# A change to a kernel

A Trainium2 kernel in Tile for eight cores. Each change is traced through the code before it is run; then its result is given, and at the end why.

## The inputs

From the reference program:

~~~python
kernel_name = 'mk_macaron_d1_jaxref_r8_b13800'
_drawn_inputs = setup_float32
def setup_float32(seed: int=0):
    np.random.seed(seed)
    _w = jnp.asarray
    def _L0_attn_setup():
        import math
        import jax, jax.numpy as jnp
        import numpy as np
        HEADS = 16
        key = jax.random.key(0)
        k1, k2, k3, k4, k5 = jax.random.split(key, 5)
        B, S, D = (2, 256, 128)
        return {'x': jax.random.normal(k1, (B, S, D), dtype=jnp.float32), 'Wqkv': jax.random.normal(k2, (3 * D, D), dtype=jnp.float32) * (1.0 / math.sqrt(D)), 'bqkv': jax.random.normal(k3, (3 * D,), dtype=jnp.float32) * 0.02, 'Wo': jax.random.normal(k4, (D, D), dtype=jnp.float32) * (1.0 / math.sqrt(D)), 'bo': jax.random.normal(k5, (D,), dtype=jnp.float32) * 0.02}
    _L0_attn_in = _L0_attn_setup()
    def _L0_ffn_setup():
        import jax, jax.numpy as jnp
        import numpy as np
        D_MODEL = 128
        D_MLP = 512
        N_EXPERTS = 8
        TOP_K = 2
        BATCH = 1
        POS = 256
        key = jax.random.key(0)
        k0, k1, k2, k3, k4 = jax.random.split(key, 5)
        s = 0.02
        x = jax.random.normal(k0, (BATCH, POS, D_MODEL), jnp.float32)
        W_gate = jax.random.normal(k1, (D_MODEL, N_EXPERTS), jnp.float32) * s
        We_gate = jax.random.normal(k2, (N_EXPERTS, D_MODEL, D_MLP), jnp.float32) * s
        We_in = jax.random.normal(k3, (N_EXPERTS, D_MODEL, D_MLP), jnp.float32) * s
        We_out = jax.random.normal(k4, (N_EXPERTS, D_MLP, D_MODEL), jnp.float32) * s
        return {'x': x, 'W_gate': W_gate, 'We_gate': We_gate, 'We_in': We_in, 'We_out': We_out}
    _L0_ffn_in = _L0_ffn_setup()
    _d = {'L0_attn_x': _L0_attn_in['x'], 'L0_attn_Wqkv': _L0_attn_in['Wqkv'], 'L0_attn_bqkv': _L0_attn_in['bqkv'], 'L0_attn_Wo': _L0_attn_in['Wo'], 'L0_attn_bo': _L0_attn_in['bo'], 'L0_ffn_W_gate': _L0_ffn_in['W_gate'], 'L0_ffn_We_gate': _L0_ffn_in['We_gate'], 'L0_ffn_We_in': _L0_ffn_in['We_in'], 'L0_ffn_We_out': _L0_ffn_in['We_out']}
    _x0 = _d['L0_attn_x']
    _d['L0_attn_x'] = jax.random.normal(jax.random.fold_in(jax.random.key(0), 1), (4, 512, 128), dtype=_x0.dtype)
    del _x0
    return _d
def setup_float32(seed=0):
    import zlib
    import numpy as np
    out = dict(_drawn_inputs(seed))
    spreads = {}
    factors = {'L0_attn_bqkv': 5.671,
     'L0_attn_bo': 2.837,
     'L0_ffn_W_gate': 8.0,
     'L0_ffn_We_gate': 7.041,
     'L0_ffn_We_in': 7.02,
     'L0_ffn_We_out': 7.017}
    for name, (base, spread) in spreads.items():
        noise = np.random.default_rng([zlib.crc32(name.encode()), seed]).standard_normal(out[name].shape)
        drawn = base * np.exp(spread * noise) if base else spread * noise
        out[name] = jnp.asarray(drawn.astype(out[name].dtype))
    for name, factor in factors.items():
        out[name] = (out[name] * factor).astype(out[name].dtype)
    return out
def setup_inputs():
    return {k: jnp.asarray(v).astype(jnp.bfloat16) for k, v in setup_float32(0).items()}
~~~

## The kernel

This version passes the check below.

~~~python
import concourse.bass as bass
import concourse.tile as tile
from concourse import mybir
from concourse.masks import make_identity
BF = mybir.dt.bfloat16
HF = mybir.dt.float16
F32 = mybir.dt.float32
ALU = mybir.AluOpType
ACT = mybir.ActivationFunctionType
SC = 1.0 / 16.0
RS8 = float(8 ** -0.5)
KIND = {}
for n in range(2):
    for t in range(2):
        for e in (1, 4, 6):
            KIND[n, t, e] = "P"
LOOK = 80.0
LEAD = 6000.0
def input_shard_spec():
    return {"L0_attn_x": (("core_a", "core_b"), "hbm", None)}
class Op:
    def __init__(self, eng, dur, deps, fn, alloc=0, frees=(), table=None, name="", bank=None):
        self.eng, self.dur, self.fn, self.alloc, self.frees = eng, dur, fn, alloc, list(frees)
        self.deps = [d for d in deps if d is not None]
        self.table, self.name, self.bank = table, name, bank
        self.lead = name == "post(1, 0)"
        self.succ, self.tail, self.start, self.end = [], 0.0, None, None
RING = (2, 3, 4, 5, 6, 7)
PAIRS = (4, 6)
def plan(ops):
    for o in ops:
        for d in o.deps:
            d.succ.append(o)
    for o in reversed(ops):
        o.tail = o.dur + max([s.tail + (60 if s.eng == o.eng else 190) for s in o.succ], default=LEAD if o.lead else 0.0)
    users = {}
    for o in ops:
        for a in o.frees:
            users[a] = users.get(a, 0) + 1
    free = {b: 0.0 for b in RING}
    engt = {}
    cur = {"ACT": "silu"}
    todo = list(ops)
    order = []
    while todo:
        cand = []
        for o in todo:
            if any(d.end is None for d in o.deps):
                continue
            r = max([d.end + (60 if d.eng == o.eng else 190) for d in o.deps], default=0.0)
            bk = None
            if o.alloc == 1:
                if not free:
                    continue
                bk = min(free, key=lambda b: free[b])
                r = max(r, free[bk])
            elif o.alloc == 2:
                prs = [(max(free[b], free[b + 1]), b) for b in PAIRS if b in free and b + 1 in free]
                if not prs:
                    continue
                t, bk = min(prs)
                r = max(r, t)
            s = max(r, engt.get(o.eng, 0.0))
            if o.table and cur["ACT"] != o.table:
                s += 1283
            cand.append((s, o, bk))
        first = min(cand, key=lambda c: c[0])
        s, o, bk = max((c for c in cand if c[1].eng == first[1].eng and c[0] <= first[0] + LOOK), key=lambda c: c[1].tail)
        o.start, o.end = s, s + o.dur
        if o.alloc:
            o.bank = bk
            for b in range(bk, bk + o.alloc):
                del free[b]
        if o.table:
            cur["ACT"] = o.table
        engt[o.eng] = o.end
        for a in o.frees:
            users[a] -= 1
            if users[a] == 0:
                for b in range(a.bank, a.bank + a.alloc):
                    free[b] = o.end + 190
        order.append(o)
        todo.remove(o)
    order.sort(key=lambda o: (o.start, o.end))
    return order
def build(env):
    ops = []
    E = env
    def add(eng, dur, deps, fn, *a, **k):
        alloc, frees, table, name = k.pop("alloc", 0), k.pop("frees", ()), k.pop("table", None), k.pop("name", "")
        o = Op(eng, dur, deps, None, alloc, frees, table, name)
        o.fn = (lambda: getattr(E, fn)(o, *a))
        ops.append(o)
        return o
    xld = [add("DMAx%d" % t, 2300 + 150 * t, [], "nop", name="ldx") for t in range(2)]
    gld = add("DMAg", 2700, [], "nop", name="ldg")
    wld = [add("DMAw%d" % e, 3200 + 1180 * (e + 1), [], "nop", name=f"ldw{e}") for e in range(8)]
    cld = add("DMAc", 3200 + 1180 * 6.5, [], "nop", name="ldc")
    c0 = add("POOL", 900, [], "nop", name="ident")
    def ln_t(key, deps, cpeng="DVE"):
        a = add("DVE", 210, deps, "bn", key, name=f"bn{key}")
        b = add("DVE", 85, [a], "aggr", key, name=f"ag{key}")
        b = add("DVE", 75, [b], "ve", key, name=f"ve{key}")
        c = add("POOL", 505, [b], "rstd", key, name=f"rs{key}")
        d = add("DVE", 230, [c], "norm", key, name=f"h{key}")
        e = add("PE", 60, [d, c0], "hT", key, alloc=1, name=f"T{key}")
        return add(cpeng, 135 if cpeng == "DVE" else 165, [e], "hTc_" + cpeng, key, e, frees=[e], name=f"hTc{key}")
    def ffn(n, t, deps, acc_dep):
        key = (n, t)
        hT = ln_t(key, deps)
        lg = add("PE", 40, [hT, gld], "lg", key, alloc=1, name=f"lg{key}")
        mx = add("DVE", 80, [lg], "mx", key, lg, name=f"mx{key}")
        bs = add("DVE", 75, [mx], "bs", key, name=f"bs{key}")
        m2 = add("DVE", 130, [mx], "m2", key, lg, frees=[lg], name=f"m2{key}")
        th = add("ACT", 70, [bs], "th", key, lg, frees=[lg], name=f"th{key}")
        w = add("DVE", 80, [th, m2], "w", key, name=f"w{key}")
        hw = []
        for f in range(2):
            wb = add("PE", 230, [w], "wb", key, f, alloc=1, name=f"wb{key}{f}")
            hw.append(add("DVE", 600, [wb], "hw", key, f, wb, frees=[wb], name=f"hw{key}{f}"))
        y = acc_dep
        sil = []
        for e in range(8):
            wd = wld[e] if n == 0 else None
            g = add("PE", 230, [hT, wd], "g", key, e, alloc=1, name=f"g{key}{e}")
            h = add("PE", 230, [hw[e // 4], wd], "h", key, e, alloc=1, name=f"h{key}{e}")
            kind = KIND.get((n, t, e))
            if kind == "T":
                tt = add("ACT", 478, [g], "tanhg", key, e, g, name=f"tg{key}{e}")
                s = add("DVE", 602, [tt], "sg", key, e, g, frees=[g], name=f"sg{key}{e}")
            else:
                s = add("ACT", 478, [g], "silu", key, e, g, frees=[g], table="silu", name=f"s{key}{e}")
                sil.append(s)
            if kind in ("P", "E"):
                hc = add("ACT", 478, [h], "hcp", key, e, h, frees=[h], name=f"hc{key}{e}")
                m = add("POOL" if kind == "P" else "DVE", 1150 if kind == "P" else 340, [s, hc], "mul2", key, e, name=f"m{key}{e}")
            else:
                m = add("DVE", 602, [s, h], "mul", key, e, h, frees=[h], name=f"m{key}{e}")
            y = add("PE", 230, [m, y], "y", key, e, name=f"y{key}{e}")
        p = add("DVE", 210, [y], "post", key, name=f"post{key}")
        return p, sil, hT
    def attn(t, x1, acc_dep, consts, exp_after):
        key = ("a", t)
        hT = ln_t(key, [x1])
        tr = {}
        for qk in (1, 0):
            q = add("PE", 130, [hT, consts], "qk", key, qk, alloc=1, name=f"qk{key}{qk}")
            ce = "ACT" if t == 0 else "DVE"
            qc = add(ce, 165 if ce == "ACT" else 200, [q], "qkc", key, qk, q, ce, frees=[q], name=f"qc{key}{qk}")
            tr[qk] = add("DVE", 602, [qc], "qkT", key, qk, name=f"tr{key}{qk}")
        v = add("PE", 450, [hT, consts], "v", key, alloc=1, name=f"v{key}")
        vc = add("DVE", 210, [v], "vc", key, v, frees=[v], name=f"vc{key}")
        o, exps = acc_dep, []
        for c in range(4):
            es = []
            for hh in range(2):
                sc = add("PE", 225, [tr[0], tr[1]], "sc", key, c, hh, alloc=2, name=f"sc{key}{c}{hh}")
                es.append(add("ACT", 904, [sc] + exp_after, "exp", key, c, hh, sc, frees=[sc], table="exp", name=f"ex{key}{c}{hh}"))
            exps += es
            o = add("PE", 240, es + [vc, o], "av", key, c, name=f"av{key}{c}")
        ot = add("DVE", 600, [o], "Ot", key, name=f"Ot{key}")
        rc = add("DVE", 170, [ot], "rc", key, name=f"rc{key}")
        vl = add("DVE", 205, [rc], "vals", key, name=f"vl{key}")
        vt = add("PE", 60, [vl], "vT", key, alloc=1, name=f"vT{key}")
        vtc = add("DVE", 135, [vt], "vTc", key, vt, frees=[vt], name=f"vTc{key}")
        po = add("PE", 130, [vtc], "po", key, alloc=1, name=f"po{key}")
        x2 = add("DVE", 210, [po], "x2", key, po, frees=[po], name=f"x2{key}")
        return x2, ot, exps
    f1 = [ffn(0, t, [xld[t]], None) for t in range(2)]
    ct = add("PE", 300, [cld, c0], "ct", alloc=1, name="ct")
    cc = add("DVE", 700, [ct], "cc", ct, frees=[ct], name="cc")
    sils = f1[0][1][-1:] + f1[1][1][-1:]
    a0 = attn(0, f1[0][0], f1[0][0], cc, sils)
    a1 = attn(1, f1[1][0], f1[1][0], cc, sils)
    f2 = [ffn(1, 0, [a0[0]], a0[1]), ffn(1, 1, [a1[0]], a1[1])]
    return ops
class Emit:
    def __init__(self, tc, ins, pools):
        self.tc, self.nc = tc, tc.nc
        self.cp, self.wp, self.dp, pp = pools
        nc, cp = self.nc, self.cp
        self.ps = pp.tile([128, 8, 512], F32, name="ps")
        x_d = ins["L0_attn_x"]
        self.x_in = cp.tile([128, 2, 128], BF, name="x_in")
        xv = x_d.rearrange("o (t p) d -> p (o t) d", p=128)
        nc.sync.dma_start(out=self.x_in[:, 0, :], in_=xv[:, 0, :])
        nc.scalar.dma_start(out=self.x_in[:, 1, :], in_=xv[:, 1, :])
        self.wgate = cp.tile([128, 8], BF, name="wgate")
        nc.scalar.dma_start(out=self.wgate[:], in_=ins["L0_ffn_W_gate"][:, :])
        self.wg, self.wi, self.we = [], [], []
        wqkv_d, bqkv_d = ins["L0_attn_Wqkv"], ins["L0_attn_bqkv"]
        self.wqkv_n = cp.tile([128, 4, 128], BF, name="wqkv_n")
        self.brow = cp.tile([1, 512], BF, name="brow")
        for e0, n in ((0, 1), (1, 1), (2, 2), (4, 2), (6, 2)):
            if e0 == 6:
                nc.sync.dma_start(out=self.wqkv_n[:, 0:3, :], in_=wqkv_d.rearrange("(c p) d -> p c d", p=128))
                nc.sync.dma_start(out=self.wqkv_n[:, 3, :], in_=ins["L0_attn_Wo"][:, :])
                nc.sync.dma_start(out=self.brow[:, 0:384], in_=bqkv_d[:].unsqueeze(0))
                nc.sync.dma_start(out=self.brow[:, 384:512], in_=ins["L0_attn_bo"][:].unsqueeze(0))
            for lst, key, nm in ((self.wg, "L0_ffn_We_gate", "wg"), (self.wi, "L0_ffn_We_in", "wi"), (self.we, "L0_ffn_We_out", "we")):
                src = ins[key]
                if nm == "we":
                    t = cp.tile([128, n, 4, 128], BF, name=f"{nm}{e0}")
                    nc.sync.dma_start(out=t[:], in_=src[e0:e0 + n].rearrange("e (p c) d -> p e c d", c=4))
                else:
                    t = cp.tile([128, n, 512], BF, name=f"{nm}{e0}")
                    nc.sync.dma_start(out=t[:], in_=src[e0:e0 + n].rearrange("e p m -> p e m"))
                lst += [t[:, i] for i in range(n)]
        self.idh = cp.tile([128, 128], HF, name="idh")
        make_identity(nc, self.idh[:])
        self.mhalf = cp.tile([128, 1], F32, name="mhalf")
        nc.vector.memset(self.mhalf[:], -0.5)
        warm = cp.tile([128, 1], F32, name="warm")
        nc.scalar.activation(warm[:], self.mhalf[:], ACT.Silu)
        self.dum = cp.tile([128, 512], BF, name="dum")
        nc.vector.memset(self.dum[:], 0.0)
        for i in range(9):
            nc.tensor.matmul(self.ps[:, 7, :], lhsT=self.dum[:, 0:128], rhs=self.dum[:], start=True, stop=True)
        self.ones = cp.tile([1, 128], BF, name="ones")
        nc.vector.memset(self.ones[:], 1.0)
        self.wqk9 = cp.tile([128, 2, 16, 9], BF, name="wqk9")
        self.b9 = cp.tile([1, 2, 16, 9], BF, name="b9")
        self.wv = cp.tile([128, 16, 8], BF, name="wv")
        self.woT = cp.tile([128, 128], BF, name="woT")
        self.bv = cp.tile([128, 4, 8], BF, name="bv")
        self.idb = cp.tile([128, 128], BF, name="idb")
        self.vp = [cp.tile([128, 4, 4, 32], BF, name=f"vp{t}") for t in range(2)]
        self.qkp = [cp.tile([128, 2, 16, 32], BF, name=f"qkp{t}") for t in range(2)]
        nc.gpsimd.tensor_copy(self.idb[:], self.idh[:])
        self.x1 = cp.tile([128, 2, 128], F32, name="x1")
        self.x2_ = cp.tile([128, 2, 128], F32, name="x2")
        self.x3 = cp.tile([128, 2, 128], BF, name="x3")
        self.d = {}
    def late_consts(self):
        nc = self.nc
        nc.gpsimd.memset(self.wqk9[:], 0.0)
        nc.gpsimd.memset(self.b9[:, 0], 0.0)
        nc.gpsimd.memset(self.b9[:, 1], 1.0)
        for t in range(2):
            nc.gpsimd.memset(self.qkp[t][:].bitcast(F32), 0.0)
            nc.gpsimd.memset(self.vp[t][:].bitcast(F32), 0.0)
            nc.gpsimd.memset(self.vp[t][:, :, :, 8:9], 1.0)
    def bank(self, o, n=512):
        return self.ps[:, o.bank, 0:n]
    def src(self, key):
        n, t = key
        return (self.x_in if n == 0 else self.x1 if n == "a" else self.x2_)[:, t, :]
    def nm(self, key):
        return f"{key[0]}{key[1]}"
    def til(self, pool, shape, dt, base, key, sub="", **k):
        r = pool.tile(shape, dt, tag=base, name=base, **k)
        self.d[(base, key, sub)] = r
        return r
    def nop(self, o):
        pass
    def bn(self, o, key):
        self.nc.vector.bn_stats(self.til(self.wp, [128, 6], F32, "st", key)[:], self.src(key))
    def aggr(self, o, key):
        self.nc.vector.bn_aggr(self.til(self.wp, [128, 2], F32, "mv", key)[:], self.d["st", key, ""][:])
    def ve(self, o, key):
        self.nc.vector.tensor_scalar_add(self.til(self.wp, [128, 1], F32, "ve", key)[:], self.d["mv", key, ""][:, 1:2], 1e-5)
    def rstd(self, o, key):
        self.nc.gpsimd.tensor_tensor(self.til(self.wp, [128, 1], F32, "rs", key)[:], self.d["ve", key, ""][:], self.mhalf[:], op=ALU.pow)
    def norm(self, o, key):
        h = self.til(self.wp, [128, 128], HF, "h", key)
        self.nc.vector.tensor_scalar(h[:], self.src(key), self.d["mv", key, ""][:, 0:1], self.d["rs", key, ""][:], op0=ALU.subtract, op1=ALU.mult)
    def hT(self, o, key):
        self.nc.tensor.transpose(self.bank(o).bitcast(HF)[:, 0:128], self.d["h", key, ""][:], self.idh[:])
    def hTc_DVE(self, o, key, e):
        self.nc.vector.tensor_copy(self.til(self.wp, [128, 128], HF, "hT", key, bufs=6)[:], self.bank(e).bitcast(HF)[:, 0:128])
    def lg(self, o, key):
        self.nc.tensor.matmul(self.bank(o, 8), lhsT=self.d["hT", key, ""][:], rhs=self.wgate[:], start=True, stop=True)
    def mx(self, o, key, lg):
        self.nc.vector.max(self.til(self.wp, [128, 8], F32, "mx", key)[:], self.bank(lg, 8))
    def bs(self, o, key):
        mx = self.d["mx", key, ""]
        self.nc.vector.tensor_scalar(self.til(self.wp, [128, 1], F32, "bs", key)[:], mx[:, 0:1], mx[:, 1:2], -0.5, op0=ALU.add, op1=ALU.mult)
    def m2(self, o, key, lg):
        mx = self.d["mx", key, ""]
        self.nc.vector.tensor_scalar(self.til(self.wp, [128, 8], F32, "m2", key)[:], self.bank(lg, 8), mx[:, 1:2], 0.5 * SC, op0=ALU.is_ge, op1=ALU.mult)
    def th(self, o, key, lg):
        self.nc.scalar.activation(self.til(self.wp, [128, 8], F32, "th", key)[:], self.bank(lg, 8), ACT.Tanh, bias=self.d["bs", key, ""][:], scale=1.0)
    def w(self, o, key):
        self.nc.vector.scalar_tensor_tensor(self.til(self.wp, [128, 8], HF, "w", key)[:], self.d["th", key, ""][:], 1.0, self.d["m2", key, ""][:], op0=ALU.add, op1=ALU.mult)
    def wb(self, o, key, f):
        w = self.d["w", key, ""]
        for i in range(4):
            self.nc.tensor.matmul(self.bank(o)[:, i * 128:(i + 1) * 128], lhsT=w[:, 4 * f + i:4 * f + i + 1].broadcast_to([128, 128]), rhs=self.idh[:], start=True, stop=True)
    def hw(self, o, key, f, wb):
        hT = self.d["hT", key, ""]
        hw = self.til(self.wp, [128, 4, 128], HF, f"hw{f}", key)
        self.nc.vector.tensor_tensor(hw[:], self.bank(wb).rearrange("p (e t) -> p e t", e=4), hT[:].unsqueeze(1).broadcast_to([128, 4, 128]), op=ALU.mult)
    def g(self, o, key, e):
        for c in range(4):
            self.nc.tensor.matmul(self.bank(o)[:, c * 128:(c + 1) * 128], lhsT=self.wg[e][:, c::4], rhs=self.d["hT", key, ""][:], start=True, stop=True)
    def h(self, o, key, e):
        for c in range(4):
            self.nc.tensor.matmul(self.bank(o)[:, c * 128:(c + 1) * 128], lhsT=self.wi[e][:, c::4], rhs=self.d[f"hw{e // 4}", key, ""][:, e % 4, :], start=True, stop=True)
    def silu(self, o, key, e, g):
        self.nc.scalar.activation(self.til(self.dp, [128, 512], HF, "s", key, e)[:], self.bank(g), ACT.Silu)
    def tanhg(self, o, key, e, g):
        self.nc.scalar.activation(self.til(self.dp, [128, 512], HF, "tg", key, e)[:], self.bank(g), ACT.Tanh, scale=0.5)
    def sg(self, o, key, e, g):
        self.nc.vector.scalar_tensor_tensor(self.til(self.dp, [128, 512], HF, "s", key, e)[:], self.d["tg", key, e][:], 1.0, self.bank(g), op0=ALU.add, op1=ALU.mult)
    def mul(self, o, key, e, h):
        hid = self.til(self.dp, [128, 512], HF, "hid", key, e)
        s = self.d["s", key, e]
        if KIND.get(key + (e,)) == "T":
            self.nc.vector.scalar_tensor_tensor(hid[:], s[:], 0.5, self.bank(h), op0=ALU.mult, op1=ALU.mult)
        else:
            self.nc.vector.tensor_mul(hid[:], s[:], self.bank(h))
    def hcp(self, o, key, e, h):
        self.nc.scalar.activation(self.til(self.dp, [128, 512], HF, "hc", key, e)[:], self.bank(h), ACT.Copy)
    def mul2(self, o, key, e):
        eng = self.nc.gpsimd if KIND.get(key + (e,)) == "P" else self.nc.vector
        eng.tensor_tensor(self.til(self.dp, [128, 512], HF, "hid", key, e)[:], self.d["s", key, e][:], self.d["hc", key, e][:], op=ALU.mult)
    def y(self, o, key, e):
        hid = self.d["hid", key, e]
        for c in range(4):
            self.nc.tensor.matmul(self.ps[:, key[1], 0:128], lhsT=hid[:, c * 128:(c + 1) * 128], rhs=self.we[e][:, c, :], start=(e == 0 and c == 0), stop=(e == 7 and c == 3))
    def post(self, o, key):
        n, t = key
        out = (self.x1 if n == 0 else self.x3)[:, t, :]
        self.nc.vector.scalar_tensor_tensor(out, self.ps[:, t, 0:128], 0.5 / SC, self.src(key), op0=ALU.mult, op1=ALU.add)
    def ct(self, o):
        nc = self.nc
        p = self.bank(o).bitcast(BF)
        for c in range(4):
            nc.tensor.transpose(p[:, c * 128:(c + 1) * 128], self.wqkv_n[:, c, :], self.idb[:])
        b4 = self.brow[:, 0:384].rearrange("o (c jj x) -> o jj c x", c=4, jj=4)
        for jj in range(4):
            nc.tensor.matmul(self.bank(o)[32 * jj:32 * jj + 32, 256:288].rearrange("p (c x) -> p c x", c=4), lhsT=self.ones[:, 0:32], rhs=b4[:, jj, :, 16:24], start=True, stop=True)
    def cc(self, o, ct):
        nc = self.nc
        p = self.bank(ct).bitcast(BF)
        pv = p[:, 0:384].rearrange("p (j x) -> p j x", x=24)
        br = self.brow[:, 0:384].rearrange("o (j x) -> o j x", x=24)
        for qk in (1, 0):
            nc.vector.tensor_copy(self.wqk9[:, qk, :, 0:8], pv[:, :, 8 * qk:8 * qk + 8])
            nc.gpsimd.tensor_copy(self.b9[:, qk, :, 0:8], br[:, :, 8 * qk:8 * qk + 8])
        nc.vector.tensor_copy(self.wv[:], pv[:, :, 16:24])
        nc.vector.tensor_copy(self.woT[:], p[:, 384:512])
        nc.vector.tensor_copy(self.bv[:], self.bank(ct)[:, 256:288].rearrange("p (c x) -> p c x", c=4))
    def qk(self, o, key, qk):
        out = self.bank(o).rearrange("p (j x) -> p j x", x=32)[:, :, 0:9]
        self.nc.tensor.matmul(out, lhsT=self.d["hT", key, ""][:], rhs=self.wqk9[:, qk], start=True, stop=False)
        self.nc.tensor.matmul(out, lhsT=self.ones[:], rhs=self.b9[:, qk], start=False, stop=True)
    def qkc(self, o, key, qk, q, ce):
        dst = self.qkp[key[1]][:, qk, :, 0:9]
        if ce == "ACT":
            self.nc.scalar.activation(dst, self.bank(q).rearrange("p (j x) -> p j x", x=32)[:, :, 0:9], ACT.Copy)
        else:
            self.nc.vector.tensor_copy(dst, self.bank(q).rearrange("p (j x) -> p j x", x=32)[:, :, 0:9])
    def qkT(self, o, key, qk):
        self.nc.vector.transpose(self.til(self.wp, [128, 512], BF, f"qkT{qk}", key)[:], self.qkp[key[1]][:, qk].rearrange("p j x -> p (j x)"))
    def v(self, o, key):
        pv = self.bank(o)[:, 0:128].rearrange("p (h c d) -> p h c d", h=4, c=4)
        wv = self.wv[:].rearrange("p (c jj) x -> p jj c x", jj=4)
        for h in range(4):
            for jj in range(4):
                self.nc.tensor.matmul(pv[32 * jj:32 * jj + 32, h], lhsT=self.d["hT", key, ""][:, 32 * h:32 * h + 32], rhs=wv[:, jj], start=True, stop=True)
    def vc(self, o, key, v):
        pv = self.bank(v)[:, 0:128].rearrange("p (h c d) -> p h c d", h=4, c=4)
        self.nc.vector.tensor_tensor(self.vp[key[1]][:, :, :, 0:8], pv, self.bv[:].unsqueeze(1).broadcast_to([128, 4, 4, 8]), op=ALU.add)
    def sc(self, o, key, c, hh):
        kT, qT = self.d["qkT1", key, ""], self.d["qkT0", key, ""]
        for k in range(2):
            h = 2 * hh + k
            self.nc.tensor.matmul(self.ps[:, o.bank + k, :], lhsT=kT[32 * h:32 * h + 9, c * 128:(c + 1) * 128], rhs=qT[32 * h:32 * h + 9, :], start=True, stop=True)
    def exp(self, o, key, c, hh, sc):
        P = self.til(self.dp, [128, 1024], BF, "P", key, (c, hh), bufs=8)
        self.nc.scalar.activation(P[:], self.ps[:, sc.bank:sc.bank + 2, :].rearrange("p b n -> p (b n)"), ACT.Exp, scale=RS8)
    def av(self, o, key, c):
        for h in range(4):
            P = self.d["P", key, (c, h // 2)]
            self.nc.tensor.matmul(self.ps[32 * h:32 * h + 32, key[1], :], lhsT=self.vp[key[1]][:, h, c, :], rhs=P[:, (h % 2) * 512:(h % 2 + 1) * 512], start=(c == 0), stop=(c == 3))
    def Ot(self, o, key):
        self.nc.vector.transpose(self.til(self.wp, [128, 16, 32], F32, "Ot", key)[:].rearrange("p j d -> p (j d)"), self.ps[:, key[1], :])
    def rc(self, o, key):
        self.nc.vector.reciprocal(self.til(self.wp, [128, 16, 1], F32, "rc", key)[:], self.d["Ot", key, ""][:, :, 8:9])
    def vals(self, o, key):
        self.nc.vector.tensor_tensor(self.til(self.wp, [128, 16, 8], HF, "vals", key)[:], self.d["Ot", key, ""][:, :, 0:8], self.d["rc", key, ""][:].broadcast_to([128, 16, 8]), op=ALU.mult)
    def vT(self, o, key):
        self.nc.tensor.transpose(self.bank(o).bitcast(HF)[:, 0:128], self.d["vals", key, ""][:].rearrange("p j d -> p (j d)"), self.idh[:])
    def vTc(self, o, key, vt):
        self.nc.vector.tensor_copy(self.til(self.wp, [128, 128], HF, "vT", key)[:], self.bank(vt).bitcast(HF)[:, 0:128])
    def po(self, o, key):
        self.nc.tensor.matmul(self.bank(o, 128), lhsT=self.d["vT", key, ""][:], rhs=self.woT[:], start=True, stop=False)
        self.nc.tensor.matmul(self.bank(o, 128), lhsT=self.ones[:], rhs=self.brow[:, 384:512], start=False, stop=True)
    def x2(self, o, key, po):
        self.nc.vector.tensor_add(self.x2_[:, key[1], :], self.bank(po, 128), self.x1[:, key[1], :])
def kernel(tc, ins, outs):
    nc = tc.nc
    out = outs[0]
    with (
        tc.tile_pool(name="const", bufs=1) as cp,
        tc.tile_pool(name="work", bufs=2) as wp,
        tc.tile_pool(name="deep", bufs=4) as dp,
        tc.tile_pool(name="psum", bufs=1, space=bass.MemoryType.PSUM) as pp,
    ):
        with tc.manual_schedule():
            em = Emit(tc, ins, (cp, wp, dp, pp))
            ops = plan(build(em))
            late = False
            for o in ops:
                if not late and o.start > 5000:
                    em.late_consts()
                    late = True
                o.fn()
        every = cp.tile([128, 8, 256], BF, name="every")
        with tc.collective(replica_groups=[list(range(8))], shared_outs=[every[:]], sems=1) as cc:
            (recv,) = cc.sems
            inc = cc.remote_dma_broadcast_einops(every[:], em.x3[:].rearrange("p t d -> p (t d)"), remote_sem=recv, repeat="R p f -> S p R f")
            cc.wait_inc(recv, inc, acquire=[every[:]])
        nc.sync.dma_start(out=out.rearrange("b (u t p) d -> p (b u) t d", u=2, t=2), in_=every[:].rearrange("p r (t d) -> p r t d", t=2))
~~~

## The check

Each version is built for the chip and then run in the instruction-level simulator with its race detector on. The run must end, and the outputs must be finite and agree with the reference within bounds. A version can fail by a data race, a semaphore race, a deadlock, NaN or inf, wrong values, a read of memory that it has not written, or a refusal by the build. The simulator fills memory that was never written with NaN and refuses most reads of bytes that still belong to an earlier tile. Tile gives a tile its slot at its first write; tiles of one tag take their slots in the order in which the code first writes them, while other ready work may be reordered; a deadlock over slots is found when the kernel is built. The race detector takes semaphore waits and drains, with what follows from them, as order. Queue order serves between TensorE's matmuls and transposes, except in the row-tile case below; on another engine it does not order a compute instruction's write after an earlier compute instruction's read, whatever the distance. It also counts as data races, when nothing orders them, two engines on one PSUM bank and 32-partition quadrant, reads included; two matmuls from different row tiles of one tiling mode into one bank and quadrant; and two Pool instructions in which different Q7 cores both read or both write the same 16 partitions, the cores being counted from each operand's start partition. A wait on an engine's compute instruction covers its earlier compute instructions. Most reads of SBUF or PSUM bytes last written under another tensor's name are refused, padding included.

## Change 1, to the kernel above

~~~diff
--- before.py
+++ after.py
@@ -15,6 +15,7 @@
         for e in (1, 4, 6):
             KIND[n, t, e] = "P"
 LOOK = 80.0
+AHEAD = 2
 LEAD = 6000.0
 def input_shard_spec():
     return {"L0_attn_x": (("core_a", "core_b"), "hbm", None)}
@@ -94,8 +95,8 @@
         return o
     xld = [add("DMAx%d" % t, 2300 + 150 * t, [], "nop", name="ldx") for t in range(2)]
     gld = add("DMAg", 2700, [], "nop", name="ldg")
-    wld = [add("DMAw%d" % e, 3200 + 1180 * (e + 1), [], "nop", name=f"ldw{e}") for e in range(8)]
-    cld = add("DMAc", 3200 + 1180 * 6.5, [], "nop", name="ldc")
+    wld = [[add(f"DMAw{e}{k}", 3200 + 1190 * e + 400 * k, [], "nop", name=f"ldw{e}{k}") for k in range(3)] for e in range(8)]
+    cld = add("DMAc", 13600, [], "nop", name="ldc")
     c0 = add("POOL", 900, [], "nop", name="ident")
     def ln_t(key, deps, cpeng="DVE"):
         a = add("DVE", 210, deps, "bn", key, name=f"bn{key}")
@@ -110,20 +111,21 @@
         hT = ln_t(key, deps)
         lg = add("PE", 40, [hT, gld], "lg", key, alloc=1, name=f"lg{key}")
         mx = add("DVE", 80, [lg], "mx", key, lg, name=f"mx{key}")
-        bs = add("DVE", 75, [mx], "bs", key, name=f"bs{key}")
+        bs = add("DVE", 130, [mx], "bs", key, name=f"bs{key}")
         m2 = add("DVE", 130, [mx], "m2", key, lg, frees=[lg], name=f"m2{key}")
-        th = add("ACT", 70, [bs], "th", key, lg, frees=[lg], name=f"th{key}")
+        th = add("ACT", 150, [bs], "th", key, lg, frees=[lg], name=f"th{key}")
         w = add("DVE", 80, [th, m2], "w", key, name=f"w{key}")
         hw = []
         for f in range(2):
             wb = add("PE", 230, [w], "wb", key, f, alloc=1, name=f"wb{key}{f}")
             hw.append(add("DVE", 600, [wb], "hw", key, f, wb, frees=[wb], name=f"hw{key}{f}"))
         y = acc_dep
-        sil = []
+        sil, hs = [], []
         for e in range(8):
-            wd = wld[e] if n == 0 else None
-            g = add("PE", 230, [hT, wd], "g", key, e, alloc=1, name=f"g{key}{e}")
-            h = add("PE", 230, [hw[e // 4], wd], "h", key, e, alloc=1, name=f"h{key}{e}")
+            wd = wld[e] if n == 0 else [None] * 3
+            g = add("PE", 230, [hT, wd[0], hs[e - AHEAD] if e >= AHEAD else None], "g", key, e, alloc=1, name=f"g{key}{e}")
+            h = add("PE", 230, [hw[e // 4], wd[1]], "h", key, e, alloc=1, name=f"h{key}{e}")
+            hs.append(h)
             kind = KIND.get((n, t, e))
             if kind == "T":
                 tt = add("ACT", 478, [g], "tanhg", key, e, g, name=f"tg{key}{e}")
@@ -136,7 +138,7 @@
                 m = add("POOL" if kind == "P" else "DVE", 1150 if kind == "P" else 340, [s, hc], "mul2", key, e, name=f"m{key}{e}")
             else:
                 m = add("DVE", 602, [s, h], "mul", key, e, h, frees=[h], name=f"m{key}{e}")
-            y = add("PE", 230, [m, y], "y", key, e, name=f"y{key}{e}")
+            y = add("PE", 230, [m, y, wd[2]], "y", key, e, name=f"y{key}{e}")
         p = add("DVE", 210, [y], "post", key, name=f"post{key}")
         return p, sil, hT
     def attn(t, x1, acc_dep, consts, exp_after):
@@ -191,12 +193,7 @@
         wqkv_d, bqkv_d = ins["L0_attn_Wqkv"], ins["L0_attn_bqkv"]
         self.wqkv_n = cp.tile([128, 4, 128], BF, name="wqkv_n")
         self.brow = cp.tile([1, 512], BF, name="brow")
-        for e0, n in ((0, 1), (1, 1), (2, 2), (4, 2), (6, 2)):
-            if e0 == 6:
-                nc.sync.dma_start(out=self.wqkv_n[:, 0:3, :], in_=wqkv_d.rearrange("(c p) d -> p c d", p=128))
-                nc.sync.dma_start(out=self.wqkv_n[:, 3, :], in_=ins["L0_attn_Wo"][:, :])
-                nc.sync.dma_start(out=self.brow[:, 0:384], in_=bqkv_d[:].unsqueeze(0))
-                nc.sync.dma_start(out=self.brow[:, 384:512], in_=ins["L0_attn_bo"][:].unsqueeze(0))
+        for e0, n in ((e, 1) for e in range(8)):
             for lst, key, nm in ((self.wg, "L0_ffn_We_gate", "wg"), (self.wi, "L0_ffn_We_in", "wi"), (self.we, "L0_ffn_We_out", "we")):
                 src = ins[key]
                 if nm == "we":
@@ -206,6 +203,10 @@
                     t = cp.tile([128, n, 512], BF, name=f"{nm}{e0}")
                     nc.sync.dma_start(out=t[:], in_=src[e0:e0 + n].rearrange("e p m -> p e m"))
                 lst += [t[:, i] for i in range(n)]
+        nc.sync.dma_start(out=self.wqkv_n[:, 0:3, :], in_=wqkv_d.rearrange("(c p) d -> p c d", p=128))
+        nc.sync.dma_start(out=self.wqkv_n[:, 3, :], in_=ins["L0_attn_Wo"][:, :])
+        nc.sync.dma_start(out=self.brow[:, 0:384], in_=bqkv_d[:].unsqueeze(0))
+        nc.sync.dma_start(out=self.brow[:, 384:512], in_=ins["L0_attn_bo"][:].unsqueeze(0))
         self.idh = cp.tile([128, 128], HF, name="idh")
         make_identity(nc, self.idh[:])
         self.mhalf = cp.tile([128, 1], F32, name="mhalf")
@@ -395,7 +396,7 @@
     with (
         tc.tile_pool(name="const", bufs=1) as cp,
         tc.tile_pool(name="work", bufs=2) as wp,
-        tc.tile_pool(name="deep", bufs=4) as dp,
+        tc.tile_pool(name="deep", bufs=12) as dp,
         tc.tile_pool(name="psum", bufs=1, space=bass.MemoryType.PSUM) as pp,
     ):
         with tc.manual_schedule():
~~~

### Trace

1. Hunks in order.
- `AHEAD = 2`: a new module constant.
- `wld` becomes eight lists of three planner entries; `cld` gets a fixed 13600. Planner only.
- `bs` goes 75 to 130 and `th` 70 to 150. Planner durations.
- `hs` is added; `g` waits on `wd[0]` and `hs[e - AHEAD]`, `h` on `wd[1]`. Touches the emission order and the banks in `RING`.
- `y` also waits on `wd[2]`.
- The weight loop now loads one expert per tile; the four `wqkv_n`/`brow` loads move behind it.
- Pool `deep` goes from 4 to 12 slots: tags `s`, `hid`, `hc`. `P` keeps its `bufs=8`.

2. Does the new `wld` shape break a consumer? The only use is `wd = wld[e] if n == 0 else [None] * 3`. For n=0, e=0 the ends are 3200, 3600, 4000; for e=7 they are 11530, 11930, 12330. For n=1 all three are None, and `self.deps = [d for d in deps if d is not None]` drops them. Each DMA entry has an engine name of its own, and its function is `nop`. Nothing in the chip program waits on these entries; the real loads are ordered by Tile through the tile accesses. Closed.

3. Does the new edge form a cycle in the plan? `g(e)` depends on `h(e-2)`, which was added earlier in the same loop; `h(e)` has no edge to `g(e)`. For e=0 and e=1 the conditional gives None. For e=7 it is `hs[5]`. `reversed(ops)` still visits successors first. No cycle.

4. Can the planner run out of candidates? `min(cand, ...)` raises if every ready op needs a bank and none is free. That needs all six of banks 2..7 held by `h` tiles whose `g` has no bank, since `g` banks are freed by `silu` alone, and for e in 1, 4, 6 `hcp` frees the `h` bank without `g`. The holders that can stick are e = 2, 3, 5, 7 of both t; `g(0)` and `g(1)` carry no new edge and precede the gate chain.

5. Test of the order with tails. Let Y be the tail of `y(2)`; one `y` step costs 290. Second FFN, t=0, once `hw0` is ready: `h(0)` goes first, since it feeds `g(2)` and has the earliest `y`. Then `h(1)` = 230+190+478+190+1150+190+290+Y = 2718+Y. `h(2)` through `g(4)` is 290+2428+Y-580 = 2138+Y. `g(2)` is 230+190+478+190+602+190+Y = 1880+Y. `g(4)` is 1848+Y, `g(3)` 1590+Y, and `h(3)` 1300+Y.

6. So `h(2)` may take a bank before `g(2)`, but `g(3)` comes before `h(3)`. With both t active this leaves about two banks held by `h(2)`; the banks of `h(0)` come back through `mul`, those of `h(1)` through `hcp`. When a bank comes back, competing ops get the same start from `free[bk]`, and the larger tail wins, which among the remaining ops of one token tile is `g(2)`. In the first FFN the `g` weights come 400 before the `h` weights of the same expert, which favours `g` further. The full-ring state is not reached by this trace, though the whole plan is not evaluated entry by entry.

7. Are recycled banks emitted in a safe order? The bank is reusable at `free[b] = o.end + 190` of the last freeing op, and a new user starts no earlier. `order.sort(key=lambda o: (o.start, o.end))` therefore emits every reader before the next writer, and every producer before its consumer. Tile then adds the semaphores for the pairs on one bank. `lg` is read by `mx` and `m2` on the vector engine and `th` on the scalar engine; the altered durations may swap `m2` and `th`, yet both read one tile and one bank, so Tile serializes them. The Trainium skill's PSUM page counts two engines in one bank and quadrant as a collision even for reads; that serialization is what keeps it away.

8. Do the accumulators in banks 0 and 1 keep their order? `y(e)` keeps its dep on the earlier `y`, `start=(e == 0 and c == 0)` stays first, and `RING` excludes 0 and 1. `av` still waits on `post`, and the second `y` chain on `Ot`. The extra `wd[2]` can only delay. No two groups are open in one of these banks.

9. Weight loads: who writes the bytes that each `g`, `h` and `y` reads? The loop yields (0,1) to (7,1). `wg` and `wi` tiles are [128,1,512], filled from `src[e:e+1]` as `p e m`; `we` is [128,1,4,128] from `e (p c) d`, c=4. `lst += [t[:, i] for i in range(n)]` appends one view, so index e is expert e and each list has 8. Names run `wg0`..`wg7`, `wi0`..`wi7`, `we0`..`we7`: distinct, one slot each in the bufs=1 pool. Row p, chunk c of `we` is MLP index 4p+c, matching `self.wg[e][:, c::4]`. Right values.

10. The four moved loads write `wqkv_n` whole (columns 0:3 and 3) and `brow` whole (0:384 and 384:512). They are still emitted inside `Emit.__init__`, ahead of `ct` and `po`, their first readers. No read precedes them in the code.

11. `late_consts` is emitted at the first op starting after 5000, and `cc` depends on `cld` at 13600, so its copies into `wqk9` and `b9` still come after the memsets. `qkp` and `vp` likewise: `qkc` and `vc` depend on `cc`.

12. Slots. Does any first write wait on a release that sits behind it? `s`, `hid` and `hc` get 12 slots. `hid` 13 needs the first `y`; an expert on Pool costs 1150 and holds back only the next few experts, so a lag of 12 is out of reach. For `s`, the mate `h` trails `g` by at most a couple of experts. The work tags at 2 slots (`hw0`, `mv`, `w`) are reused by a later stage whose data flows from the earlier one. `P` keeps 8 slots for 16 tiles: tile 9 waits on `av` of chunk 0, whose `vc` likely precedes it, by planned times and not by an edge. Likely closes.

13. Space: `deep` holds 3 × 12 × 1024 B plus 8 × 2048 B, that is 52 KiB, up from 28. Weights stay at 24 KiB; the other constants with `every` and the work tags are a few tens of KiB. The Trainium skill's SBUF page leaves about 208 KiB usable. Far away.

14. Weighing. No dtype or engine of any instruction changes; the change reorders emission, splits loads and adds slots. The riskiest new point is `h(2)` holding ring banks ahead of `g(2)`; it likely closes on `c[1].tail`, which within one token tile gives `g(2)` the next bank. The residual risk is a planner or slot stall. Forecast: the version passes.

Verdict before the run: it passes the check (chance of passing: 90 in 100).

### Result

The version passed the check.

## Why change 1 passed

A near version deadlocked:

~~~text
concourse.bass_interp.DeadlockException: Deadlock detected!
Tile s_305 (needed by I-306, InstActivation from kernel.py::299) is waiting for a slot of tag 's' (without tag= or offset=, a tile's tag is its name) of pool 'deep' (bufs=4); all of that tag's slots are held by s_252, s_273, s_285, s_295.
If the tiles on a line above must be live at the same time, raise bufs= for their tag or give some of them another tag.
Core 0, ins I-318, InstActivation from kernel.py::299 deadlocked waiting for instruction I-306, InstActivation from kernel.py::299 to start in instruction I-318
[cut]
~~~

From that version to this one:

~~~diff
--- before.py
+++ after.py
@@ -16,4 +16,5 @@
             KIND[n, t, e] = "P"
 LOOK = 80.0
+AHEAD = 2
 LEAD = 6000.0
 def input_shard_spec():
@@ -120,9 +121,10 @@
             hw.append(add("DVE", 600, [wb], "hw", key, f, wb, frees=[wb], name=f"hw{key}{f}"))
         y = acc_dep
-        sil = []
+        sil, hs = [], []
         for e in range(8):
             wd = wld[e] if n == 0 else [None] * 3
-            g = add("PE", 230, [hT, wd[0]], "g", key, e, alloc=1, name=f"g{key}{e}")
+            g = add("PE", 230, [hT, wd[0], hs[e - AHEAD] if e >= AHEAD else None], "g", key, e, alloc=1, name=f"g{key}{e}")
             h = add("PE", 230, [hw[e // 4], wd[1]], "h", key, e, alloc=1, name=f"h{key}{e}")
+            hs.append(h)
             kind = KIND.get((n, t, e))
             if kind == "T":
@@ -395,5 +397,5 @@
         tc.tile_pool(name="const", bufs=1) as cp,
         tc.tile_pool(name="work", bufs=2) as wp,
-        tc.tile_pool(name="deep", bufs=4) as dp,
+        tc.tile_pool(name="deep", bufs=12) as dp,
         tc.tile_pool(name="psum", bufs=1, space=bass.MemoryType.PSUM) as pp,
     ):
~~~

The place most likely to break was the `s` tag of pool `deep`. Each `s` tile is written by `silu` and released only when `mul` or `mul2` has read it, and that reader also needs the `h` product of the same expert. Both token tiles share the tag, sixteen gate steps of four matmuls each in every FFN, and the emission order comes from `plan`.

In the near version `g` had only `[hT, wd[0]]`, so the planner could emit gate matmuls and their `silu` far ahead of the matching `h`, and `deep` had 4 slots. Its message fits this: `s_305`, needed by I-306, a scalar activation, waits for tag `s` (bufs=4) while `s_252`, `s_273`, `s_285` and `s_295` hold every slot, and the later I-318 waits for I-306. Likely the releases of those four sat behind scalar work queued after I-306, such as an `hcp`; the cut message does not name the releasing instructions.

Two lines close it here. `hs[e - AHEAD] if e >= AHEAD else None` lets `g` of expert e be planned only after `h` of expert e-2 of that token tile, so gates cannot run away. `tc.tile_pool(name="deep", bufs=12)` gives `s`, `hid` and `hc` 12 slots each. Which of the two would suffice alone is not run.

On a chip. No chip run of this version is shown, and a pass in the simulator leaves that open.

The trace in hindsight. Step 12 decided it, but thinly: "the mate `h` trails `g` by at most a couple of experts" bounds one token tile, and two token tiles share tag `s`. Step 3's edge supplies the bound that step 12 uses.

Step 4 is false in "That needs all six of banks 2..7 held by `h` tiles whose `g` has no bank": an `sc` op holds two banks until its `exp`, and every `exp` also waits for the last first-FFN `silu` of both token tiles, so `sc` ops of t=0 may hold banks 4 to 7 while gates of t=1 still need a bank. That `g(0)` and `g(1)` "precede the gate chain" rests on planned times, not on an edge. Step 5 is false in "`h(0)` goes first": by its own method `h(0)` is 290+1880+Y = 2170+Y, below the 2718+Y of `h(1)`, and when both can start together after `hw0` the larger tail, `h(1)`, is taken first. Step 8 is false in "No two groups are open in one of these banks": the four `av` groups of a token tile are open in its bank together from c=0 to c=3, which is harmless because each keeps to its own 32-partition quadrant.

The pass settles the planner-stall doubt of steps 4 to 6 and the slot doubt of step 12.

To carry over. When a planner chooses emission order for tiles of one tag, check how far producers can run ahead of the op that releases each tile, summed over every stream that shares the tag, against its `bufs`.
